# A change to a kernel

A Trainium2 kernel in Tile. Each change is traced through the code before it is run; then its result is given, and at the end why.

## The inputs

From the reference program:

~~~python
kernel_name = 'mk_flamingo_gated_d4_seqx_r4_766c80'
~~~

The reference program's inputs, by name, type and shape:

~~~text
x: float32 [4, 512, 512]
ctx_1024: float32 [4, 512, 256]
fside_BxSx2_0: float32 [4, 512, 2]
g_xattn: float32 [4]
g_ffn: float32 [4]
L0_xattn_Wq: float32 [512, 512]
L0_xattn_bq: float32 [512]
L0_xattn_Wk: float32 [256, 512]
L0_xattn_bk: float32 [512]
L0_xattn_Wv: float32 [256, 512]
L0_xattn_bv: float32 [512]
L0_xattn_Wkv_dca: float32 [256, 1024]
L0_xattn_bkv_dca: float32 [1024]
L0_xattn_qn_w: float32 [32]
L0_xattn_qn_b: float32 [32]
L0_xattn_kn_w: float32 [32]
L0_xattn_kn_b: float32 [32]
L0_xattn_kn_dca_w: float32 [32]
L0_xattn_kn_dca_b: float32 [32]
L0_xattn_Wo: float32 [512, 512]
L0_xattn_bo: float32 [512]
L0_ffn_up_weight: float32 [2048, 512]
L0_ffn_down_weight: float32 [512, 2048]
L0_ffn_up_scale: float32 [2048]
L0_ffn_down_scale: float32 [512]
L0_ffn_output_scale: float32 [1]
L1_xattn_Wq: float32 [128, 256]
L1_xattn_bq: float32 [128]
L1_xattn_Wk: float32 [128, 256]
L1_xattn_bk: float32 [128]
L1_ffn_weight: int8 [512, 512]
L1_ffn_w_scale: float32 [512, 1]
L1_ffn_bias: float32 [512]
L2_xattn_in_proj_w: float32 [512, 256]
L2_xattn_conv_w: float32 [512, 4]
L2_xattn_conv_b: float32 [512]
L2_xattn_x_proj_w: float32 [48, 512]
L2_xattn_dt_proj_w: float32 [512, 16]
L2_xattn_dt_proj_b: float32 [512]
L2_xattn_A_log: float32 [512, 16]
L2_xattn_D: float32 [512]
L2_ffn_gate_w: float32 [8, 512]
L2_ffn_w_gate: float32 [8, 512, 352]
L2_ffn_w_up: float32 [8, 512, 352]
L2_ffn_w_down: float32 [8, 352, 512]
L3_xattn_Wq: float32 [512, 512]
L3_xattn_Wkv: float32 [256, 1024]
L3_xattn_Wout: float32 [512, 512]
L3_xattn_bout: float32 [512]
L3_ffn_Wsh_up: float32 [2, 512, 256]
L3_ffn_Wsh_down: float32 [2, 256, 512]
L3_ffn_Wrt_up: float32 [16, 512, 256]
L3_ffn_Wrt_down: float32 [16, 256, 512]
L3_ffn_W_router: float32 [512, 16]
~~~

## The kernel

This version passes the check below. Parts that the changes do not touch are left out, as marked.

~~~python
import math
from contextlib import ExitStack, contextmanager
import concourse.bass as bass
import concourse.tile as tile
from concourse import mybir
from concourse.masks import make_identity
from concourse._compat import with_exitstack
F32 = mybir.dt.float32
BF16 = mybir.dt.bfloat16
F16 = mybir.dt.float16
I8 = mybir.dt.int8
I32 = mybir.dt.int32
U32 = mybir.dt.uint32
AF = mybir.ActivationFunctionType
ALU = mybir.AluOpType
AX = mybir.AxisListType
P = 128
NB = 4
S = 512
D = 512
DC = D // P
TB = S // P
NT = NB * TB
CTX = 256
CC = CTX // P
class Behind:
    def __init__(self):
        self.waiting = []
    def __call__(self, f, *args, more=False):
        if not more:
            self.end()
        self.waiting.append((f, args))
# ... lines 33 to 36 left out
class Net:
    def __init__(self, ctx, tc, a):
        self.nc, self.tc, self.a = tc.nc, tc, a
        self.last = None
        nc = self.nc
        self.const = ctx.enter_context(tc.tile_pool(name="const", bufs=1))
        self.dp = ctx.enter_context(
            tc.tile_pool(name="rows", bufs=1, space=bass.MemoryType.DRAM)
        )
        self.gx = self.const.tile([P, 4], F32, name="gx")
        self.gf = self.const.tile([P, 4], F32, name="gf")
# ... lines 48 to 50 left out
        for b in range(NB):
            for t in range(b * TB, (b + 1) * TB):
                xt = self.const.tile([P, D], F32, name=f"x_{t}")
                nc.scalar.dma_start(xt, a["x"][t * P : (t + 1) * P, :])
                self.x.append(xt)
        self.ident = self.const.tile([P, P], F32, name="ident")
        make_identity(nc, self.ident)
        self.tri = self.const.tile([P, P], F32, name="tri")
        nc.gpsimd.memset(self.tri, 1.0)
        nc.gpsimd.affine_select(
            out=self.tri, in_=self.tri, pattern=[[1, P]], compare_op=ALU.is_gt, fill=0.0,
            base=0, channel_multiplier=-1,
# ... lines 63 to 72 stand in the diff
        for e in (1e-5, 1e-6):
            t = self.const.tile([P, 1], F32, name=f"eps{len(self.eps)}")
            nc.gpsimd.memset(t, e)
            self.eps[e] = t
        nc.scalar.activation(self.gx, self.gx, AF.Tanh)
        nc.scalar.activation(self.gf, self.gf, AF.Tanh)
    @contextmanager
    def pools(self, **bufs):
        with ExitStack() as stack:
            for name, n in bufs.items():
                space = {"space": bass.MemoryType.PSUM} if name[0:2] == "ps" else {}
# ... lines 84 to 100 stand in the diff
            t, self.a["ctxT"][:, b * S : (b + 1) * S].rearrange("(c p) n -> p c n", p=P)
        )
        return t
    def w(self, name):
        return self.wp.tile([P, 2048], F32, tag="w", name=name)
    def u(self, name):
        return self.up.tile([P, 2048], F32, tag="u", name=name)
    def t(self, name):
        return self.tp.tile([P, 512], F32, tag="t", name=name)
    def s(self, name, n, key=None, dtype=F32):
        return self.sp.tile([P, n], dtype, tag=key or name, name=name)
    def mm(self, name):
        return self.ps1.tile([P, 512], F32, tag="mm", name=name)
    def sc(self, name):
        return self.ps2.tile([P, 2, 512], F32, tag="sc", name=name)
    def bcast(self, name, src):
        t = self.bp.tile([P, 512], F32, tag="bc", name=name)
        self.nc.sync.dma_start(t, src.partition_broadcast(P))
        return t
    def evict(self, i, out, in_):
        if i % 2:
# ... lines 122 to 128 stand in the diff
        mv = mv.rearrange("p (t k) -> p t k", k=2)
        for i, x in enumerate(tiles):
            st = self.s(f"st_{name}_{i}", 6, "st")
# ... lines 132 to 139 stand in the diff
        mv, rs = self.lnstats(name, tiles)
        outs = []
        for i, x in enumerate(tiles):
            xl = out[:, i, :] if out is not None else self.t(f"xl_{name}_{i}")
            nc.vector.tensor_scalar(
                xl, x, mv[:, i, 0:1], rs[:, i : i + 1], op0=ALU.subtract, op1=ALU.mult
# ... lines 146 to 154 stand in the diff
            for i in range(TB):
                nc.tensor.transpose(
                    pt[:, i * P : (i + 1) * P], xl[i][:, c * P : (c + 1) * P], self.ident
                )
            self.evict(c, xT[:, c, :], pt)
        return xT
    def transposed(self, name, src, dst, i=0, tied=False):
        pt = self.mm(f"ptr_{name}")
        for c in range(4):
            ins = self.nc.tensor.transpose(
                pt[:, c * P : (c + 1) * P], src[:, c * P : (c + 1) * P], self.ident
            ).ins
            if tied:
                self.tie(ins)
        self.evict(i, dst, pt.rearrange("p (c n) -> p c n", c=4))
    def chain(self, out, pairs, tied=False):
        for i, (l, r) in enumerate(pairs):
            ins = self.nc.tensor.matmul(
                out, lhsT=l, rhs=r, start=(i == 0), stop=(i == len(pairs) - 1)
            ).ins
            if tied:
                self.tie(ins)
    def tie(self, ins):
        if self.last is not None:
            self.tc.add_manual_dep(
                ins, self.last.name,
                mybir.DependencyInfo(mybir.DependencyClass.NoSync, mybir.DependencyReason.DATA),
                reason="order of products",
            )
        self.last = ins
    def together(self, products, after=()):
        tc = self.tc
        for i, (out, l, r, flags) in enumerate(products):
            with ExitStack() as stack:
                if i:
                    stack.enter_context(tc.high_priority())
                ins = self.nc.tensor.matmul(out, lhsT=l, rhs=r, **flags).ins
            self.tie(ins)
            for other in after if i == 0 else ():
                tc.add_manual_dep(
                    ins, other.name,
                    mybir.DependencyInfo(mybir.DependencyClass.Sync, mybir.DependencyReason.DATA),
                    reason="start together",
                )
    def s0(self):
        nc, a = self.nc, self.a
        H, HD, M, ND = 16, 32, 496, 16
# ... lines 202 to 206 left out
        wo = self.w("s0_wo").rearrange("p (c n) -> p c n", c=DC)
# ... lines 208 to 215 left out
        bo = self.bcast("s0_bo", a["s0_bo"])
# ... lines 217 to 254 left out
        def squares(name, src, va, rows=P):
# ... lines 256 to 258 left out
        def normed(name, v, va, rows=P):
# ... lines 260 to 264 left out
        stats, made = {}, {}
# ... lines 266 to 296 left out
            def turned(k, y, dst, wi):
                pt = self.sc(f"s0_pt{k}_{b}_{y}").rearrange("p i (g n) -> p i g n", g=4)
                for i in range(2):
                    for g in range(4):
                        lo = (2 * y + i) * 512 + g * P
                        nc.tensor.transpose(pt[:, i, g, :], room[k][:, lo : lo + P], self.ident)
                for i in range(2):
                    lo = (2 * y + i) * P
                    nc.scalar.activation(
                        dst[:, :, lo : lo + P], pt[:, i], AF.Identity,
                        scale=nw[:, wi : wi + 1], bias=nw[:, wi + 1 : wi + 2],
                    )
            def xT(y):
                if y == 0:
                    mv, rs = stats[b]
                    room["xl"] = []
                    for i, x in enumerate(xs):
                        xl = self.t(f"s0_xl_{b}_{i}")
                        nc.vector.tensor_scalar(
                            xl, x, mv[:, i, 0:1], rs[:, i : i + 1], op0=ALU.subtract, op1=ALU.mult
                        )
                        room["xl"].append(xl)
                    room["xT"] = self.u(f"s0_xT_{b}").rearrange("p (c n) -> p c n", c=DC)
                pt = self.sc(f"s0_ptx_{b}_{y}")
                for i in range(2):
                    for t in range(TB):
                        nc.tensor.transpose(
                            pt[:, i, t * P : (t + 1) * P],
                            room["xl"][t][:, (2 * y + i) * P : (2 * y + i + 1) * P],
                            self.ident,
                        )
                self.evict(y, room["xT"][:, 2 * y : 2 * y + 2, :], pt)
# ... lines 329 to 462 left out
                pt = self.ps2.tile([P, TB * P], BF16, tag="sc", name=f"s0_ptm_{b}_{g}")
# ... lines 464 to 501 left out
        behind, later = Behind(), Behind()
# ... lines 503 to 553 left out
        def flush(what):
            last, what.waiting = what.waiting, []
# ... lines 556 to 563 left out
        for _ in range(LEAD):
            parts, freed, after = next(beside)
            self.together(parts, freed)
            after()
        for b in range(NB):
# ... lines 569 to 572 left out
            for g in range(4):
                for k in range(TB):
                    n = min(P, M - k * P)
                    prs = [None, None]
                    for i in (1, 0):
                        pl = self.ps4.tile([P, 2, S], F32, tag="pl", name=f"pl_s0_{b}_{g}_{k}_{i}")
                        parts, less = [], []
                        for j in (2 * i, 2 * i + 1):
                            rows = slice(32 * j, 32 * (j + 1))
                            out = pl[0:n, j % 2, :]
                            parts.append((
                                out, kT[rows, g, k * P : k * P + n], qT[rows, g, :],
                                dict(start=True, stop=False),
                            ))
                            less.append((
                                out, ones16[rows, 0:n], maxT[b, g][rows, :],
                                dict(start=False, stop=True),
                            ))
                        more, freed, after = next(beside, None) or ([], [], None)
                        self.together(parts + more, freed)
                        self.together(less)
                        prs[i] = self.up.tile(
                            [P, 2, S], F32, tag="pr", name=f"pr_s0_{b}_{g}_{k}_{i}", bufs=4
                        )
                        nc.scalar.activation(prs[i][0:n], pl[0:n], AF.Exp)
                        if after:
                            after()
                        flush((later, behind)[i])
                        if i == 1:
                            behind(weigh, b, g, k, prs, more=True)
                        slot += 1
# ... lines 604 to 611 stand in the diff
    def residual(self, t, r, gate):
        return self.nc.vector.scalar_tensor_tensor(
            self.x[t], r, gate, self.x[t], op0=ALU.mult, op1=ALU.add
        )
    def s1(self, states, aside):
# ... lines 617 to 619 left out
        for c in range(DC):
# ... lines 621 to 623 left out
            wu.append(t)
        wd = []
        for c in range(4):
# ... lines 627 to 632 left out
            wd.append(v)
# ... lines 634 to 644 left out
        def down(i, f2, hT):
            if f2 == 0:
                accs[i] = [self.mm(f"s1_acc_{i}_{t}") for t in range(HT)]
            for j in range(2):
                f = 2 * f2 + j
                for t in range(HT):
                    ins = nc.tensor.matmul(
                        accs[i][t],
                        lhsT=hT[:, j, t * P : (t + 1) * P],
                        rhs=wd[f // 4][:, f % 4, :],
                        start=(f == 0),
                        stop=(f == FC - 1),
                    ).ins
                    self.tie(ins)
            if f2 == FC // 2 - 1:
                for t in range(HT):
                    r = self.t(f"s1_r_{i}_{t}")
                    nc.vector.tensor_tensor(r, accs[i][t], ds, op=ALU.mult)
                    self.residual(i * HT + t, r, self.gf[:, 0:1])
# ... lines 664 to 731 left out
        MAGIC = 1.5 * 2.0**23
# ... lines 733 to 737 left out
        bias = self.bcast("s3_bias", a["s3_bias"])
# ... lines 739 to 757 left out
                pt = self.ps1.tile([P, 512], BF16, tag="mm", name=f"s3_pt_{b}_{t}")
# ... lines 759 to 772 left out
    def states(self):
# ... lines 774 to 796 left out
        rows = [
            {k: self.dp.tile([n, S], F32, name=f"s4_{k}_{b}") for k, n in names} for b in range(NB)
        ]
# ... lines 800 to 885 left out
        for piece in pieces(0):
# ... lines 887 to 906 left out
        waiting, done, rest = None, None, None
        for b in range(NB):
            todo = pieces(b + 1) if b + 1 < NB else []
            for e in range(EC):
                dl, du = (row(k, b, e) for k in ("dl", "du"))
                y = self.psb.tile([P, 2, S], F32, tag="y", name=f"s4_y_{b}_{e}")
                for n in range(0, N, 2):
# ... lines 914 to 920 left out
                    if done:
                        rest = channels_done(*done)
                        done = None
                    if n == 6:
                        u = row("u", b, e)
                    if n == N - 2:
                        done = b, e, u, y
                    if todo and n % 6 == 2:
                        todo.pop(0)()
                    yield
        summed(*waiting)
        channels_done(*done)()
    def s4(self, aside):
        nc = self.nc
        EC = DC
        for b in range(NB):
# ... lines 937 to 941 left out
            self.ln(f"s4_{b}", self.x[b * TB : (b + 1) * TB], out=g)
            nc.scalar.activation(g4, g4, AF.Silu)
            for e in range(EC):
                nc.vector.tensor_tensor(g[:, e, :], g[:, e, :], y[:, e, :], op=ALU.mult)
            for t in range(TB):
                pt = self.mm(f"s4_pt_{b}_{t}")
                for e in range(EC):
                    nc.tensor.transpose(
# ... lines 950 to 960 stand in the diff
                self.chain(
                    pr[:, t * E : (t + 1) * E],
                    [
                        (xT[:, c, (t % TB) * P : (t % TB + 1) * P], wr[:, c, :])
                        for c in range(DC)
                    ],
                )
        three = lambda v: v.rearrange("p (t e) -> p t e", e=E)
        wide = lambda v: v.unsqueeze(2).to_broadcast([P, NT, E])
        down = self.const.tile([P, E], F32, name=f"{name}_down")
        for e in range(E):
            nc.gpsimd.memset(down[:, e : e + 1], float(E - e))
        down = down.unsqueeze(1).to_broadcast([P, NT, E])
        big = lambda k: self.sp.tile([P, NT * E], F32, tag=f"top_{k}", name=f"{name}_{k}", bufs=1)
        row = lambda k: self.sp.tile([P, NT], F32, tag=f"row_{k}", name=f"{name}_{k}", bufs=1)
        p, q = three(big("p")), three(big("q"))
        m = row("m")
        nc.vector.tensor_reduce(m, three(pr[:, 0 : NT * E]), axis=AX.X, op=ALU.max, negate=True)
        nc.vector.tensor_tensor(p, three(pr[:, 0 : NT * E]), wide(m), op=ALU.add)
        nc.scalar.activation(p, p, AF.Exp)
        nc.vector.tensor_reduce(m, p, axis=AX.X, op=ALU.add)
        nc.vector.reciprocal(m, m)
        nc.vector.tensor_tensor(p, p, wide(m), op=ALU.mult)
        hots, tops = [], []
        for i in range(2):
            top = self.const.tile([P, NT], F32, name=f"{name}_top{i}")
            nc.vector.tensor_reduce(top, p, axis=AX.X, op=ALU.max)
            nc.vector.tensor_tensor(q, p, wide(top), op=ALU.is_equal)
            nc.vector.tensor_tensor(q, q, down, op=ALU.mult)
            nc.vector.tensor_reduce(m, q, axis=AX.X, op=ALU.max)
            hot = three(big(f"hot{i}"))
            nc.vector.tensor_tensor(hot, q, wide(m), op=ALU.is_equal)
            if i == 0:
                nc.vector.scalar_tensor_tensor(p, hot, -2.0, p, op0=ALU.mult, op1=ALU.add)
            hots.append(hot)
            tops.append(top)
        return hots, tops, m, wide
# ... lines 998 to 1002 left out
    def places(self, name, hots, E):
        nc = self.nc
        blocks = self.sorted[name][0]
        MAGIC = 1.5 * 2.0**23
        t3 = lambda v: v.rearrange("p (t e) -> p t e", e=E)
        tmp = lambda k, n: self.sp.tile([P, n], F32, tag=f"pl_{k}", name=f"{name}_{k}", bufs=1)
        room = self.u(f"{name}_room")
        hot, keep, cnt, upto = (room[:, 256 * k : 256 * k + NT * E] for k in range(4))
        nc.vector.tensor_tensor(t3(hot), hots[0], hots[1], op=ALU.add)
        before = self.mm(f"{name}_before")[:, 0 : NT * E]
        inside = self.mm(f"{name}_inside")[:, 0 : NT * E]
        nc.tensor.matmul(before, lhsT=self.tri, rhs=hot, start=True, stop=True)
# ... lines 1015 to 1021 left out
        nc.vector.tensor_tensor_scan(upto, keep, cnt, 0.0, op0=ALU.mult, op1=ALU.add)
# ... lines 1023 to 1026 left out
        nc.vector.tensor_scalar(nb, nb, MAGIC, None, op0=ALU.add)
        nc.vector.tensor_scalar(nb, nb, -MAGIC, None, op0=ALU.add)
        end = tmp("end", E)
        nc.vector.tensor_tensor_scan(
            end, self.ones[:, 0:E], nb, 0.0, op0=ALU.mult, op1=ALU.add
        )
        js = tmp("js", blocks)
        nc.gpsimd.iota(
            js, pattern=[[1, blocks]], base=0, channel_multiplier=0,
            allow_small_or_imprecise_dtypes=True,
        )
        le = room[:, 1024 : 1024 + blocks * E].rearrange("p (j e) -> p j e", e=E)
        nc.vector.tensor_tensor(
            le,
            end.unsqueeze(1).to_broadcast([P, blocks, E]),
            js.unsqueeze(2).to_broadcast([P, blocks, E]),
            op=ALU.is_le,
        )
        of = tmp("of", blocks)
        nc.vector.tensor_reduce(of, le, axis=AX.X, op=ALU.add)
        ofi = self.sp.tile([P, blocks], I32, tag="pl_ofi", name=f"{name}_ofi", bufs=1)
        nc.vector.tensor_scalar(ofi, of, float(E - 1), None, op0=ALU.min)
        nc.vector.tensor_tensor(nb, end, nb, op=ALU.subtract)
        nc.vector.tensor_scalar(nb, nb, float(P), None, op0=ALU.mult)
        nc.vector.tensor_tensor(upto, upto, cnt, op=ALU.subtract)
        nc.vector.tensor_tensor(
            u3, u3, nb.unsqueeze(2).to_broadcast([P, E, NT]), op=ALU.add
        )
# ... lines 1055 to 1147 stand in the diff
            wg, wu = (
                w[:, k * DC * I : (k + 1) * DC * I].rearrange("p (c n) -> p c n", c=DC)
                for k in range(2)
            )
            wd = w[:, 8 * I :].rearrange("p (c n) -> p c n", c=3)
            nc.sync.dma_start(wg, a["s5_wg"][one].rearrange("e (c p) n -> p (e c) n", p=P))
            nc.sync.dma_start(wu, a["s5_wu"][one].rearrange("e (c p) n -> p (e c) n", p=P))
            nc.sync.dma_start(
                wd[:, 0:2, :], a["s5_wd"][one, 0 : 2 * P].rearrange("e (c p) n -> p (e c) n", p=P)
            )
            nc.sync.dma_start(
                wd[0 : I - 2 * P, 2:3, :], a["s5_wd"][one, 2 * P : I].rearrange("e p n -> p e n")
            )
            pg = self.sc(f"pg_s5_{j}")
            for i, ww in enumerate((wg, wu)):
                for k, (lo, n) in enumerate(parts):
                    self.chain(
                        pg[0:n, i, k * P : (k + 1) * P],
                        [(ww[:, c, lo : lo + n], xT[:, c, :]) for c in range(DC)],
                        tied=True,
                    )
            g = self.t(f"g_s5_{j}")
            last = parts[2][1]
            for rows, cols in ((P, slice(0, 2 * P)), (last, slice(2 * P, 3 * P))):
                nc.scalar.activation(g[0:rows, cols], pg[0:rows, 0, cols], AF.Silu)
                nc.vector.tensor_tensor(
                    g[0:rows, cols], g[0:rows, cols], pg[0:rows, 1, cols], op=ALU.mult
                )
            return g, wd
        def down(j, got):
            g, wd = got
            po = self.mm(f"s5_po_{j}")
            self.chain(
                po, [(g[0:n, k * P : (k + 1) * P], wd[0:n, k, :]) for k, (_, n) in enumerate(parts)],
# ... lines 1182 to 1189 stand in the diff
        x = ps.rearrange("p (m h k) -> p m h k", m=2, h=H)
        cos, sin = (v[:, t, :].unsqueeze(1).to_broadcast([P, H, 8]) for v in self.trig)
        for i in range(2):
            tmp = self.t(f"rt_{name}_{i}")[:, 0 : H * 8].rearrange("p (h k) -> p h k", h=H)
            dst = out[:, :, 8 * i : 8 * i + 8]
            nc.vector.tensor_tensor(tmp, x[:, 1, :, :], (sin, cos)[i], op=ALU.mult)
            nc.vector.tensor_tensor(dst, x[:, 0, :, :], (cos, sin)[i], op=ALU.mult)
            nc.vector.tensor_tensor(dst, dst, tmp, op=(ALU.subtract, ALU.add)[i])
    def padded(self, name, n, fill):
        rooms = [
            self.rp.tile([P, 32, 32], F32, tag=f"r{i}", name=f"{name}_r{i}", bufs=1)
            for i in range(n)
        ]
        for r in rooms:
            self.nc.gpsimd.memset(r[:, :, 16:32], 0.0)
            if fill:
                self.nc.gpsimd.memset(r[:, :, 16:17], fill)
        return rooms
    def headsT(self, name, r, put):
        v = r.rearrange("p (g h) k -> p g (h k)", g=8)
        pt = self.sc(f"pt_{name}")
# ... lines 1211 to 1215 left out
        put(pt)
    VW = 32 * 17 + 15
    def keys(self):
        nc, a = self.nc, self.a
        H, HD, VW = 32, 16, self.VW
        pos = self.const.tile([P, NT, 2], F32, name="s6_pos")
        nc.sync.dma_start(pos, a["pos"].rearrange("(t p) k -> p t k", p=P))
        fr = self.const.tile([P, 4], F32, name="s6_fr")
# ... lines 1224 to 1228 left out
        MAGIC = 1.5 * 2.0**23
# ... lines 1230 to 1264 left out
        last = None
# ... lines 1266 to 1294 left out
    def s6(self):
        nc, a = self.nc, self.a
        H, HD, VW = 32, 16, self.VW
        wq = self.w("s6_wq").rearrange("p (c n) -> p c n", c=DC)
        wo = self.w("s6_wo").rearrange("p (c n) -> p c n", c=DC)
        nc.sync.dma_start(wq, a["s6_wq"].rearrange("(c p) n -> p c n", p=P))
        bo = self.bcast("s6_bo", a["s6_bo"])
# ... lines 1302 to 1306 left out
        made, stats = {}, {}
# ... lines 1308 to 1313 left out
        def pieces(b):
            kT, qT = halves("kT", b), halves("qT", b)
            va = self.vp.tile([P, TB, VW], F32, tag="v", name=f"s6_v_{b}")
            made[b] = kT, qT, va
            for y in range(2):
                nc.sync.dma_start(kT[y], self.k6[b][:, 4 * y : 4 * y + 4, :])
            nc.sync.dma_start(va, self.v6[b].rearrange("(k p) n -> p k n", p=P))
            xs = self.x[b * TB : (b + 1) * TB]
            room = {}
            cols = lambda k: slice(k * P, (k + 1) * P)
            def xT(y):
                if y == 0:
                    mv, rs = stats[b]
                    room["xl"] = []
                    for i, x in enumerate(xs):
                        xl = self.t(f"s6_xl_{b}_{i}")
                        nc.vector.tensor_scalar(
                            xl, x, mv[:, i, 0:1], rs[:, i : i + 1], op0=ALU.subtract, op1=ALU.mult
                        )
                        room["xl"].append(xl)
                    room["xT"] = self.up.tile([P, DC, S], F32, tag="xT", name=f"s6_xT_{b}")
                pt = self.sc(f"s6_ptx_{b}_{y}")
                for i in range(2):
                    for t in range(TB):
                        nc.tensor.transpose(
                            pt[:, i, cols(t)], room["xl"][t][:, cols(2 * y + i)], self.ident
# ... lines 1340 to 1348 stand in the diff
                        nc.scalar.copy(
# ... lines 1350 to 1356 stand in the diff
                    out.append(lambda t=t: queryT(t - 1))
            return out + [lambda: None, lambda: queryT(TB - 1)]
        def maxima():
            freed = []
            def turn(b, g):
                qT = made[b][1][g // 4]
                pt = self.mm(f"s6_ptm_{b}_{g}")
# ... lines 1364 to 1371 left out
            for b in range(NB):
                kT, qT = made[b][0:2]
                for g in range(8):
                    for t in range(TB):
                        for y in range(2):
# ... lines 1377 to 1379 left out
                            ps = self.sc(f"ps_s6_{b}_{g}_{t}_{y}")
                            parts = []
                            for i in range(2):
                                rows = slice(32 * (2 * y + i), 32 * (2 * y + i + 1))
# ... lines 1384 to 1389 left out
                            def after(ps=ps, dst=top[g % 2][:, t, 2 * y : 2 * y + 2, 16:17]):
                                with self.tc.high_priority():
                                    i = nc.vector.tensor_reduce(
                                        dst, ps, axis=AX.X, op=ALU.max, negate=True
# ... lines 1394 to 1398 left out
        behind, later = Behind(), Behind()
        avs, o4s = {}, {}
        def flush(what):
            last, what.waiting = what.waiting, []
# ... lines 1403 to 1422 left out
        def norm(b, g, oT):
            if g == 0:
                o4s[b] = self.up.tile([P, TB, D], F32, tag="o", name=f"s6_o_{b}")
            po = self.mm(f"s6_pt_{b}_{g}")
            for t in range(TB):
                ts = slice(t * P, (t + 1) * P)
                nc.tensor.transpose(po[:, ts], oT[:, ts], self.ident)
            v = po.rearrange("p (t h k) -> p t h k", t=TB, h=4)
            ri = self.s(f"s6_ri_{b}_{g}", 16, "s6_ri")
            ri = ri.rearrange("p (t h k) -> p t h k", t=TB, h=4)
            nc.vector.reciprocal(ri, v[:, :, :, 16:17])
            nc.vector.tensor_tensor(
                o4s[b][:, :, 64 * g : 64 * (g + 1)].rearrange("p t (h d) -> p t h d", d=HD),
                v[:, :, :, 0:16],
                ri.to_broadcast([P, TB, 4, HD]),
# ... lines 1438 to 1441 left out
        def project(b, t):
            oT = self.t(f"s6_oTT_{b}_{t}").rearrange("p (c n) -> p c n", c=DC)
            self.transposed(f"s6_o_{b}_{t}", o4s[b][:, t, :], oT, 1)
            behind(projected, b, t, oT, more=True)
            if t < TB - 1:
                behind(project, b, t + 1, more=True)
        def projected(b, t, oT):
            po = self.mm(f"s6_po_{b}_{t}")
            self.chain(po, [(oT[:, c, :], wo[:, c, :]) for c in range(DC)])
# ... lines 1451 to 1463 stand in the diff
            self.together(parts, freed)
            after()
        for b in range(NB):
            kT, qT, _ = made[b]
            todo = pieces(b + 1) if b + 1 < NB else []
            room, count = 64 - LEAD - 2, len(todo)
            slot = 0
            for g in range(8):
                y, gi = g // 4, g % 4
                for k in range(TB):
                    prs = [None, None]
                    for i in (1, 0):
                        pl = self.ps4.tile([P, 2, S], F32, tag="pl", name=f"pl_s6_{b}_{g}_{k}_{i}")
                        parts = []
                        for j in (2 * i, 2 * i + 1):
                            rows = slice(32 * j, 32 * (j + 1))
                            parts.append((
                                pl[:, j % 2, :],
                                kT[y][rows, gi, k * P : (k + 1) * P],
                                qT[y][rows, gi, :],
                                dict(start=True, stop=True),
                            ))
                        more, freed, after = next(beside, None) or ([], [], None)
                        self.together(parts + more, freed)
                        prs[i] = self.up.tile(
                            [P, 2, S], F32, tag="pr", name=f"pr_s6_{b}_{g}_{k}_{i}", bufs=4
                        )
                        nc.scalar.activation(prs[i], pl, AF.Exp)
                        if after:
                            after()
# ... lines 1494 to 1499 left out
                        while i == 0 and todo and (count - len(todo)) * room < slot * count:
                            todo.pop(0)()
            assert not todo
        while behind.waiting or later.waiting:
            flush(later)
            flush(behind)
    def s7(self):
        nc, a = self.nc, self.a
# ... lines 1508 to 1519 stand in the diff
            wd = w[:, 1024:2048].rearrange("p (c n) -> p c n", c=2)
            nc.sync.dma_start(wu, up.rearrange("e (c p) n -> p (e c) n", p=P))
            nc.sync.dma_start(wd, dn.rearrange("e (c p) n -> p (e c) n", p=P))
            return wu, wd
        for e in range(ESH):
            wu, wd = weights(f"sh{e}", a["s7_su"][e : e + 1], a["s7_sd"][e : e + 1])
            for b in range(NB):
                ph = self.sc(f"s7_ph_{e}_{b}")
                for i in range(2):
                    self.chain(
                        ph[:, i, :],
                        [(wu[:, c, i * P : (i + 1) * P], xT[b][:, c, :]) for c in range(DC)],
                    )
                hT = []
                for i in range(2):
                    h = self.t(f"s7_h_{e}_{b}_{i}")
                    nc.scalar.activation(h, ph[:, i, :], AF.Gelu)
                    hT.append(h)
                for t in range(TB):
                    po = self.mm(f"s7_po_{e}_{b}_{t}")
                    self.chain(
                        po, [(hT[i][:, t * P : (t + 1) * P], wd[:, i, :]) for i in range(2)]
                    )
                    self.residual(b * TB + t, po, self.gf[:, 3:4])
        def up(j, xb):
            one = bass.ds(self.expert(ofi, j, ERT), 1)
            wu, wd = weights(f"rt{j}", a["s7_ru"][one], a["s7_rd"][one])
            ph = self.mm(f"s7_ph_{j}")
            for i in range(2):
                self.chain(
                    ph[:, i * P : (i + 1) * P],
                    [(wu[:, c, i * P : (i + 1) * P], xb[:, c, :]) for c in range(DC)],
                    tied=True,
# ... lines 1553 to 1555 left out
            return h, wd
        def down(j, got):
            h, wd = got
            po = self.mm(f"s7_pb_{j}")
            self.chain(
# ... lines 1561 to 1568 stand in the diff
    with net.pools(
        gp=1, cp=1, wp=3, kq=2, vp=2, up=3, bp=3, tp=6, sp=2, ps4=1, ps2=2, ps1=1
    ):
        net.s0()
    with net.pools(cp=2, wp=8, up=2, bp=1, tp=8, sp=2, gp=1, qp=3, ps1=4, psb=1):
        states = net.states()
# ... lines 1575 to 1579 left out
        net.s1(states, aside)
        for _ in states:
            pass
    with net.pools(cp=2, kp=1, rp=1, wp=8, bp=2, tp=10, sp=2, ps2=2, ps1=4):
        keys = net.keys()
        def aside(n):
            with tc.high_priority(offset=-400):
                for _ in range(n):
                    next(keys, None)
        net.s2(aside)
        net.s3(aside)
# ... lines 1591 to 1601 stand in the diff
def lay_out(i):
    import numpy as np
    i = {k: np.asarray(v) for k, v in i.items()}
    flat = lambda k: i[k].reshape(-1, i[k].shape[-1])
    kv = lambda v: np.moveaxis(v.reshape(-1, 16, 2, 32), 2, 1).reshape(-1, 1024)
# ... lines 1607 to 1675 left out
~~~

## The check

Each version is built for the chip and then run in the instruction-level simulator with its race detector on. The run must end, and the outputs must be finite and agree with the reference within bounds. A version can fail by a data race, a semaphore race, a deadlock, NaN or inf, wrong values, a read of memory that it has not written, or a refusal by the build. The simulator fills memory that was never written with NaN and refuses most reads of bytes that still belong to an earlier tile. Tile gives a tile its slot at its first write; tiles of one tag take their slots in the order in which the code first writes them, while other ready work may be reordered; a deadlock over slots is found when the kernel is built.

## Change 1, to the kernel above

~~~diff
--- before.py
+++ after.py
@@ -63,10 +63,23 @@
         )
         self.ones = self.const.tile([P, P], F32, name="ones")
         nc.gpsimd.memset(self.ones, 1.0)
+        self.pcol = self.const.tile([P, 1], F32, name="pcol")
+        nc.gpsimd.iota(
+            self.pcol, pattern=[[0, 1]], base=0, channel_multiplier=1,
+            allow_small_or_imprecise_dtypes=True,
+        )
+        self.fill = self.const.tile([P, 1], F32, name="fill")
+        nc.vector.tensor_scalar(self.fill, self.pcol, float(2 * NT * P), None, op0=ALU.add)
+        self.iota = self.const.tile([P, P], F32, name="iota")
+        nc.gpsimd.iota(
+            self.iota, pattern=[[1, P]], base=0, channel_multiplier=0,
+            allow_small_or_imprecise_dtypes=True,
+        )
         self.sorted = {}
         for name, blocks in (("s5", NT * 2 + 7), ("s7", NT * 2 + 15)):
-            rows = [self.dp.tile([blocks * P, D], F32, name=f"{name}_{k}") for k in ("xs", "ys")]
-            self.sorted[name] = (blocks, *rows)
+            xs = self.dp.tile([NT * P, D], F32, name=f"{name}_xs")
+            ys = self.dp.tile([(2 * NT + blocks) * P, D], F32, name=f"{name}_ys")
+            self.sorted[name] = (blocks, xs, ys)
         self.ident16 = self.const.tile([P, P], BF16, name="ident16")
         nc.vector.tensor_copy(self.ident16, self.ident)
         self.eps = {}
@@ -84,17 +97,6 @@
                 p = self.tc.tile_pool(name=name, bufs=n, reuse_waits="tile", **space)
                 setattr(self, name, stack.enter_context(p))
             yield
-    def fill(self, row, after):
-        for blocks, xs, _ in self.sorted.values():
-            i = self.nc.gpsimd.dma_start(
-                xs.rearrange("(j p) n -> p j n", p=P),
-                row.unsqueeze(1).to_broadcast([P, blocks, D]),
-            )
-            self.tc.add_manual_dep(
-                i.ins, after.name,
-                mybir.DependencyInfo(mybir.DependencyClass.Sync, mybir.DependencyReason.DATA),
-                reason="after the first loads",
-            )
     def context(self, name, b):
         t = self.cp.tile([P, CC, S], F32, tag="ctx", name=f"ctx_{name}_{b}")
         self.nc.sync.dma_start(
@@ -122,7 +124,7 @@
             self.nc.scalar.copy(out, in_)
         else:
             self.nc.vector.tensor_copy(out, in_)
-    def lnstats(self, name, tiles, key=""):
+    def lnstats(self, name, tiles, key="", root=True):
         nc = self.nc
         n = len(tiles)
         mv = self.s(f"mv_{name}", 2 * n, f"mv{n}{key}")
@@ -132,8 +134,20 @@
             nc.vector.bn_stats(st, x)
             nc.vector.bn_aggr(mv[:, i, :], st)
         rs = self.s(f"rs_{name}", n, f"rs{n}{key}")
-        nc.scalar.activation(rs, mv[:, :, 1], AF.Sqrt, bias=self.eps[1e-5])
-        nc.vector.reciprocal(rs, rs)
+        if root:
+            nc.scalar.activation(rs, mv[:, :, 1], AF.Sqrt, bias=self.eps[1e-5])
+            nc.vector.reciprocal(rs, rs)
+            return mv, rs
+        v, y = self.s(f"nv_{name}", n, "nv"), self.s(f"ny_{name}", n, "ny")
+        nc.vector.tensor_scalar(v, mv[:, :, 1], 1e-5, None, op0=ALU.add)
+        ints = rs.bitcast(I32)
+        nc.vector.tensor_scalar(ints, v.bitcast(I32), 1, None, op0=ALU.logical_shift_right)
+        nc.vector.tensor_scalar(ints, ints, -1, 0x5F3759DF, op0=ALU.mult, op1=ALU.add)
+        for _ in range(4):
+            nc.vector.tensor_tensor(y, rs, rs, op=ALU.mult)
+            nc.vector.tensor_tensor(y, y, v, op=ALU.mult)
+            nc.vector.tensor_scalar(y, y, -0.5, 1.5, op0=ALU.mult, op1=ALU.add)
+            nc.vector.tensor_tensor(rs, rs, y, op=ALU.mult)
         return mv, rs
     def ln(self, name, tiles, out=None):
         nc = self.nc
@@ -146,9 +160,13 @@
             )
             outs.append(xl)
         return outs
-    def lnT(self, name, b, out=None, room=None):
+    def lnT(self, name, b, rows=None, room=None):
         nc = self.nc
-        xl = self.ln(name, self.x[b * TB : (b + 1) * TB], out=out)
+        xl = self.ln(name, self.x[b * TB : (b + 1) * TB])
+        if rows is not None:
+            for i in range(TB):
+                t = b * TB + i
+                nc.sync.dma_start(rows[t * P : (t + 1) * P, :], xl[i])
         xT = (room or self.u)(f"xT_{name}").rearrange("p (c n) -> p c n", c=DC)
         for c in range(DC):
             pt = self.mm(f"pt_{name}_{c}")
@@ -604,8 +622,6 @@
                         while todo and (count - len(todo)) * room < slot * count:
                             todo.pop(0)()
             assert not todo
-            if b == 0:
-                self.fill(bo, self.last)
         while behind.waiting:
             flush(behind)
             flush(later)
@@ -950,11 +966,11 @@
                         pt[:, e * P : (e + 1) * P], g[:, e, t * P : (t + 1) * P], self.ident
                     )
                 self.residual(b * TB + t, pt, self.gx[:, 2:3])
-    def top2(self, name, xl, wr, E, keep=None):
+    def top2(self, name, wr, E, keep=None):
         nc = self.nc
         pr = self.mm(f"{name}_pr")
         for b in range(NB):
-            xT = self.lnT(f"{name}_{b}", b, out=xl[b])
+            xT = self.lnT(f"{name}_{b}", b, rows=self.sorted[name][1])
             if keep is not None:
                 keep.append(xT)
             for t in range(b * TB, (b + 1) * TB):
@@ -1055,93 +1071,134 @@
         nc.vector.tensor_tensor(
             t3(hot), t3(before), upto.rearrange("p (e t) -> p t e", t=NT), op=ALU.add
         )
-        out = []
+        at, blk = tmp("at", 2 * NT), tmp("blk", 2 * NT)
         for i in range(2):
             nc.vector.tensor_tensor(hots[i], hots[i], t3(hot), op=ALU.mult)
-            at = tmp(f"at{i}", NT)
-            nc.vector.tensor_reduce(at, hots[i], axis=AX.X, op=ALU.add)
-            ati = self.const.tile([P, NT], I32, name=f"{name}_ati{i}")
-            nc.vector.tensor_copy(ati, at)
-            out.append(ati)
-        return out, ofi
-    def scatter(self, name, rows, places):
-        nc, tc = self.nc, self.tc
-        xs = self.sorted[name][1]
-        done = []
-        for t in range(NT):
-            for ati in places:
-                i = nc.gpsimd.indirect_dma_start(
-                    out=xs,
-                    out_offset=bass.IndirectOffsetOnAxis(ap=ati[:, t : t + 1].bitcast(U32), axis=0),
-                    in_=rows[t],
-                    in_offset=None,
-                )
-                for other in done:
-                    tc.declare_no_dep(i.ins, other.ins, reason="no two scatters write the same row")
-                done.append(i)
-    def block(self, name, j):
-        if j % 4 == 0:
-            self.rows = self.u(f"{name}_xb_{j}").rearrange("p (k n) -> p k n", k=4)
-            n = min(4, self.sorted[name][0] - j)
-            self.nc.gpsimd.dma_start(
-                self.rows[:, 0:n, :],
-                self.sorted[name][1][j * P : (j + n) * P, :].rearrange("(k p) n -> p k n", p=P),
-            )
-        xT = self.t(f"{name}_xbT_{j}").rearrange("p (c n) -> p c n", c=DC)
-        self.transposed(f"{name}_xb_{j}", self.rows[:, j % 4, :], xT, 1, tied=True)
-        return xT
-    def blocks(self, name, up, down):
+            nc.vector.tensor_reduce(
+                at[:, i * NT : (i + 1) * NT], hots[i], axis=AX.X, op=ALU.add
+            )
+        base = tmp("base", blocks)
+        nc.vector.tensor_scalar(base, js, float(P), self.fill, op0=ALU.mult, op1=ALU.add)
+        nc.vector.tensor_scalar(
+            blk, at, 1.0 / P, -0.5 + 0.5 / P, op0=ALU.mult, op1=ALU.add
+        )
+        nc.vector.tensor_scalar(blk, blk, MAGIC, None, op0=ALU.add)
+        nc.vector.tensor_scalar(blk, blk, -MAGIC, None, op0=ALU.add)
+        nc.vector.scalar_tensor_tensor(at, blk, -float(P), at, op0=ALU.mult, op1=ALU.add)
+        inv = self.mm(f"{name}_inv")[:, 0 : 3 * blocks]
+        for i in range(2):
+            ts = slice(i * NT, (i + 1) * NT)
+            one = self.op.tile([P, NT, P], BF16, tag="one", name=f"{name}_one{i}")
+            what = self.op.tile([P, NT, 3, blocks], BF16, tag="what", name=f"{name}_what{i}")
+            nc.vector.tensor_tensor(
+                one,
+                self.iota.unsqueeze(1).to_broadcast([P, NT, P]),
+                at[:, ts].unsqueeze(2).to_broadcast([P, NT, P]),
+                op=ALU.is_equal,
+            )
+            nc.vector.tensor_tensor(
+                what[:, :, 0, :],
+                js.unsqueeze(1).to_broadcast([P, NT, blocks]),
+                blk[:, ts].unsqueeze(2).to_broadcast([P, NT, blocks]),
+                op=ALU.is_equal,
+            )
+            nc.vector.tensor_scalar(
+                what[:, :, 1, :], what[:, :, 0, :], self.pcol, None, op0=ALU.mult
+            )
+            nc.vector.tensor_tensor(
+                what[:, :, 2, :],
+                what[:, :, 0, :],
+                self.iota[:, ts].unsqueeze(2).to_broadcast([P, NT, blocks]),
+                op=ALU.mult,
+            )
+            for t in range(NT):
+                nc.tensor.matmul(
+                    inv,
+                    lhsT=one[:, t, :],
+                    rhs=what[:, t].rearrange("p a j -> p (a j)"),
+                    start=(i == 0 and t == 0),
+                    stop=(i == 1 and t == NT - 1),
+                )
+        inv = inv.rearrange("p (a j) -> p a j", a=3)
+        row, num = tmp("row", blocks), tmp("num", 3 * blocks)
+        num = num.rearrange("p (a j) -> p a j", a=3)
+        nc.vector.tensor_copy(num, inv)
+        nc.vector.tensor_tensor(row, num[:, 0, :], base, op=ALU.mult)
+        nc.vector.tensor_tensor(row, base, row, op=ALU.subtract)
+        nc.vector.tensor_tensor(row, row, num[:, 1, :], op=ALU.add)
+        nc.vector.scalar_tensor_tensor(
+            row, num[:, 2, :], float(P), row, op0=ALU.mult, op1=ALU.add
+        )
+        to, fr = (
+            self.sp.tile([P, blocks], I32, tag=f"pl_{k}", name=f"{name}_{k}", bufs=1)
+            for k in ("to", "from")
+        )
+        nc.vector.tensor_copy(to, row)
+        nc.vector.tensor_scalar(fr, to, NT * P - 1, None, op0=ALU.bitwise_and)
+        return (fr, to), ofi
+    def fetch(self, name, j, fr):
+        t = self.bp.tile([P, D], F32, tag="xb", name=f"{name}_xb_{j}", bufs=5)
+        self.nc.gpsimd.indirect_dma_start(
+            out=t,
+            out_offset=None,
+            in_=self.sorted[name][1],
+            in_offset=bass.IndirectOffsetOnAxis(ap=fr[:, j : j + 1].bitcast(U32), axis=0),
+        )
+        return t
+    def blocks(self, name, places, up, down):
         n = self.sorted[name][0]
-        xT, h = self.block(name, 0), None
+        fr, to = places
+        rows, done = {}, []
+        def turned(j):
+            for k in range(j, min(j + 4, n)):
+                if k not in rows:
+                    rows[k] = self.fetch(name, k, fr)
+            xT = self.t(f"{name}_xbT_{j}").rearrange("p (c n) -> p c n", c=DC)
+            self.transposed(f"{name}_xb_{j}", rows.pop(j), xT, 1, tied=True)
+            return xT
+        def put(j, po):
+            y = self.bp.tile([P, D], F32, tag="yb", name=f"{name}_yb_{j}", bufs=3)
+            self.evict(j, y, po)
+            i = self.nc.gpsimd.indirect_dma_start(
+                out=self.sorted[name][2],
+                out_offset=bass.IndirectOffsetOnAxis(ap=to[:, j : j + 1].bitcast(U32), axis=0),
+                in_=y,
+                in_offset=None,
+            )
+            for other in done:
+                self.tc.declare_no_dep(i.ins, other.ins, reason="rows of their own")
+            done.append(i)
+        xT, h = turned(0), None
         for j in range(n):
             got = up(j, xT)
             if j + 1 < n:
-                xT = self.block(name, j + 1)
+                xT = turned(j + 1)
             if h is not None:
-                self.put(name, j - 1, down(j - 1, h))
+                put(j - 1, down(j - 1, h))
             h = got
-        self.put(name, n - 1, down(n - 1, h))
+        put(n - 1, down(n - 1, h))
     def expert(self, ofi, j, E):
         return self.nc.sync.value_load(ofi[0:1, j : j + 1], min_val=0, max_val=E - 1)
-    def put(self, name, j, po):
-        if j % 4 == 0:
-            self.results = self.u(f"{name}_y_{j}").rearrange("p (k n) -> p k n", k=4)
-        self.evict(j, self.results[:, j % 4, :], po)
-        k = j % 4
-        if k == 3 or j == self.sorted[name][0] - 1:
-            self.nc.gpsimd.dma_start(
-                self.sorted[name][2][(j - k) * P : (j + 1) * P, :].rearrange(
-                    "(k p) n -> p k n", p=P
-                ),
-                self.results[:, 0 : k + 1, :],
-            )
-    def gather(self, name, places, weights, tiles=range(NT)):
-        nc = self.nc
+    def combine(self, name, weights, tiles):
+        ys = self.sorted[name][2][0 : 2 * NT * P, :].rearrange("(i t p) n -> t p i n", i=2, p=P)
         for t in tiles:
-            for i, (ati, w) in enumerate(zip(places, weights)):
-                y = self.t(f"{name}_g_{t}_{i}")
-                nc.gpsimd.indirect_dma_start(
-                    out=y,
-                    out_offset=None,
-                    in_=self.sorted[name][2],
-                    in_offset=bass.IndirectOffsetOnAxis(ap=ati[:, t : t + 1].bitcast(U32), axis=0),
-                )
-                self.residual(t, y, w[:, t : t + 1])
+            y = self.bp.tile([P, 2, D], F32, tag="y2", name=f"{name}_y2_{t}", bufs=self.y2)
+            self.nc.sync.dma_start(y, ys[t])
+            for i, w in enumerate(weights):
+                self.residual(t, y[:, i, :], w[:, t : t + 1])
     def s5(self):
         nc, a = self.nc, self.a
         E, I = 8, 352
         parts = [(0, P), (P, P), (2 * P, I - 2 * P)]
         wr = self.const.tile([P, DC, E], F32, name="s5_wr")
         nc.sync.dma_start(wr, a["s5_wr"].rearrange("(c p) e -> p c e", p=P))
-        xl = [self.w(f"s5_xl_{b}").rearrange("p (t n) -> p t n", t=TB) for b in range(NB)]
-        hots, tops, m, wide = self.top2("s5", xl, wr, E)
+        hots, tops, m, wide = self.top2("s5", wr, E)
         nc.vector.tensor_tensor(m, tops[0], tops[1], op=ALU.add)
         nc.vector.reciprocal(m, m)
         for top in tops:
             nc.vector.tensor_tensor(top, top, m, op=ALU.mult)
         wt = self.gated("s5", hots, tops, m, self.gf[:, 2:3])
         places, ofi = self.places("s5", hots, E)
-        self.scatter("s5", [xl[t // TB][:, t % TB, :] for t in range(NT)], places)
         def up(j, xT):
             one = bass.ds(self.expert(ofi, j, E), 1)
             w = self.ep.tile([P, 8 * I + 3 * 512], F32, tag="e", name=f"s5_w_{j}")
@@ -1182,8 +1239,8 @@
                 tied=True,
             )
             return po
-        self.blocks("s5", up, down)
-        self.chosen = places, wt
+        self.blocks("s5", places, up, down)
+        self.wt5 = wt
     def rope(self, name, ps, t, out):
         nc = self.nc
         H = 32
@@ -1340,9 +1397,17 @@
                         )
                 nc.scalar.copy(room["xT"][:, 2 * y : 2 * y + 2, :], pt)
             def query(t):
-                pq = self.mm(f"s6_pq_{b}_{t}")
+                if b:
+                    pq = self.mm(f"s6_pq_{b}_{t}")
+                else:
+                    pq = self.sc(f"s6_pq_{b}_{t}")[:, 0, :]
                 self.chain(pq, [(room["xT"][:, c, cols(t)], wq[:, c, :]) for c in range(DC)])
                 self.rope(f"q_{b}_{t}", pq, b * TB + t, ropes[t % 2])
+            def results():
+                self.combine("s5", self.wt5, range(b * TB, (b + 1) * TB))
+                stats[b] = self.lnstats(
+                    f"s6_{b}", self.x[b * TB : (b + 1) * TB], f"s6{b}", root=False
+                )
             def queryT(t):
                 def put(pt):
                     for y in range(2):
@@ -1350,7 +1415,7 @@
                             qT[y][:, :, cols(t)], pt[:, y, :].rearrange("p (g n) -> p g n", g=4)
                         )
                 self.headsT(f"s6q_{b}_{t}", ropes[t % 2], put)
-            out = [lambda: xT(0), lambda: xT(1)]
+            out = [results, lambda: xT(0), lambda: xT(1)]
             for t in range(TB):
                 out.append(lambda t=t: query(t))
                 if t:
@@ -1451,13 +1516,9 @@
             rr = self.t(f"s6_rr_{b}_{t}")
             nc.vector.tensor_tensor(rr, po, bo, op=ALU.add)
             self.residual(b * TB + t, rr, self.gx[:, 3:4])
-        for b in range(NB):
-            self.gather("s5", *self.chosen, range(b * TB, (b + 1) * TB))
-            stats[b] = self.lnstats(f"s6_{b}", self.x[b * TB : (b + 1) * TB], b)
-            if b == 0:
-                for piece in pieces(0):
-                    piece()
-                nc.sync.dma_start(wo, a["s6_wo"].rearrange("(c p) n -> p c n", p=P))
+        for piece in pieces(0):
+            piece()
+        nc.sync.dma_start(wo, a["s6_wo"].rearrange("(c p) n -> p c n", p=P))
         beside = maxima()
         for _ in range(LEAD):
             parts, freed, after = next(beside)
@@ -1508,12 +1569,10 @@
         ESH, ERT, I = 2, 16, 256
         wr = self.const.tile([P, DC, ERT], F32, name="s7_wr")
         nc.sync.dma_start(wr, a["s7_wr"].rearrange("(c p) e -> p c e", p=P))
-        xl = [self.w(f"s7_xl_{b}").rearrange("p (t n) -> p t n", t=TB) for b in range(NB)]
         xT = []
-        hots, tops, m, wide = self.top2("s7", xl, wr, ERT, keep=xT)
+        hots, tops, m, wide = self.top2("s7", wr, ERT, keep=xT)
         wt = self.gated("s7", hots, tops, m, self.gf[:, 3:4])
         places, ofi = self.places("s7", hots, ERT)
-        self.scatter("s7", [xl[t // TB][:, t % TB, :] for t in range(NT)], places)
         def weights(name, up, dn):
             w = self.w(f"s7_w_{name}")
             wu = w[:, 0:1024].rearrange("p (c n) -> p c n", c=DC)
@@ -1561,8 +1620,8 @@
                 po, [(h[:, i * P : (i + 1) * P], wd[:, i, :]) for i in range(2)], tied=True
             )
             return po
-        self.blocks("s7", up, down)
-        self.gather("s7", places, wt)
+        self.blocks("s7", places, up, down)
+        self.combine("s7", wt, range(NT))
 @with_exitstack
 def kernel_body(ctx: ExitStack, tc: tile.TileContext, a: dict, out: bass.AP):
     net = Net(ctx, tc, a)
@@ -1591,11 +1650,13 @@
         net.s4(aside)
         for _ in keys:
             pass
-    with net.pools(wp=4, ep=4, up=6, tp=7, sp=2, ps2=2, ps1=4):
+    net.y2 = 2
+    with net.pools(op=1, ep=4, bp=1, up=3, tp=8, sp=2, ps2=2, ps1=4):
         net.s5()
     with net.pools(wp=2, kq=4, vp=2, up=1, rp=1, tp=8, bp=1, sp=2, ps4=1, ps2=2, ps1=1):
         net.s6()
-    with net.pools(wp=8, up=7, tp=12, sp=2, ps2=2, ps1=4):
+    net.y2 = 4
+    with net.pools(op=1, wp=6, bp=1, up=6, tp=8, sp=2, ps2=2, ps1=4):
         net.s7()
     for t in range(NT):
         tc.nc.sync.dma_start(out[t * P : (t + 1) * P, :], net.x[t])
~~~

### Trace

1. Hunks in order.
- `__init__`: new const tiles `pcol`, `fill` (4096 + p), `iota`; DRAM `xs` becomes [2048, 512], `ys` [(32 + blocks)·128, 512], blocks 39 and 47.
- Method `fill` and its call in s0 removed.
- `lnstats`: `root=False` branch, a VectorE inverse square root; tags `nv`, `ny`.
- `lnT`, `top2`: `xl` now from tag `t`, stored to `xs` by `nc.sync`.
- `places`: builds an inverse map with 32 bf16 matmuls into `inv` (tag `mm`); tags `one`, `what` in pool `op`; int32 `to`, `fr`.
- `fetch`, `blocks`, `put`, `combine`: indirect gather (`xb`, 5), indirect scatter (`yb`, 3), plain load (`y2`).
- s5, s7: `xl` rooms and `scatter` dropped.
- s6: `results` becomes the first piece; `pq` from tag `sc` for b = 0.
- Pool sizes for s5, s7; `net.y2`.

2. Are `blk` and the new `at` right? at/128 − 0.5 + 0.5/128, rounded through MAGIC: at = 0 gives −0.496 → 0; at = 127 gives 0.496 → 0; at = 128 gives 0.504 → 1; at = 6015 gives 46.496 → 46. No tie arises, and `at` becomes at − 128·blk in 0..127.

3. Is `inv` exact? For slot (r, j), `one[p,t,r]·what[p,t,a,j]` sums to a hit, to p, and to `iota[:, ts]` = i·16 + t. Values 0..127 and 0..31 are exact in bf16. Width 3·47 = 141 ≤ 512, one bank, `start` only at i = 0, t = 0, all matmuls on the same columns. The Trainium skill, "PSUM — Partial Sum Buffer", asks for exactly this: the first matmul clears the bits, the rest add. `one` and `what` have one slot; i = 1 writes after the i = 0 matmuls finish, which need nothing from i = 1. Tag `mm` holds at most `pr`, `before`, `inside`, `inv`: four of four.

4. Does `row` address what `combine` reads? Filled slot: base − base + p + 128·(16i + t), matching `(i t p) n -> t p i n`. Empty slot: base = 4096 + 128j + r; the last is 4096 + 46·128 + 127 = 10111, below 79·128 = 10112. All destinations are distinct, as the Trainium skill, "DMA: Bandwidth & Descriptors", requires of a scatter, so `declare_no_dep` is truthful. Each token has two slots, so rows 0..4095 are all written. `fr = to & 2047` gives 128t + p for filled slots and some row below 2048 for empty ones; `lnT` writes all 16 tiles of `xs`. That also covers the removed `fill`, which existed for unscattered rows. aside, the blocks needed lie within 39 and 47: the 4096 slots need at most 32 + (E − 1) blocks.

5. Slots in `blocks`. turned(0) fetches 0..3 and pops 0; turned(1) fetches 4 with 1..3 live; turned(38) fetches none. At most five `xb` live, bufs = 5. Tag `t` in s5: four `xl` in `lnT`, then `xT` twice and `g` twice, under 8. In s7 the four kept `xT` plus `room` take 5 of 6 `u` slots. Tag `w`: one tile per shared expert and one per block, two or three live of 6.

6. SBUF space per partition. Const is 32 KiB of x plus roughly 5 KiB.
- s5: ep 4 × 17408 B = 68 KiB, up 24, tp 16, op 4096 + 3744 B, bp `xb` 10 + `yb` 6: about 132 + `sp` + const ≈ 175 KiB.
- s7: wp 48, up 48, tp 16, op 8.5, bp 10 + 6 + `y2` 16: 152.5 + 37 + `sp` ≈ 196 KiB, under about 208.
- s6 gains `y2` 2 × 4 KiB = 8 KiB and small tags. Known parts: wp 16, vp 2 × 8944 B, up `pr` 16 + `xT` 8 + `o` 8, rp at least 8, tp 16, bp 2 + 8, const 37: about 137 KiB. The `kq` shape in `halves` is left out, so the total cannot be formed.

7. s6 order. `results` is a piece of b and precedes `xT(0)`, which reads `stats[b]`. For b + 1 it pops during attention of b, touches `x[b+1]` only, and comes before `projected(b+1)`. `wt5` is read across pools as `chosen` was; `gated` is left out. `y2` with two slots: load t, two residuals, release. `pq = sc[:, 0, :]` is one bank, read by `rope` with one PSUM input per op; query(1) and queryT(0) need two `sc` slots, of 2. `todo` grows by one piece; the `while` pops until popped·room ≥ slot·count, which drains it once slot reaches room, below 64. Whether `maxima` asks for `qT` of b + 1 before it is traced depends on lines left out; `queryT(3)` remains the last piece, finished near slot = room.

8. Newton seed values. `ints` is `rs` viewed as int32, written by the shift before any read. The Trainium skill, "DVE: scalar operands, raw-bit mode, write accounting and state across instructions", states that logical shifts are exact in raw-bit mode and that the ALU is otherwise fp32. For v = 1: 0x3F800000 >> 1 = 0x1FC00000; 0x5F3759DF − that = 0x3F7759DF ≈ 0.966. In fp32 the result near 1.06e9 is off by at most about 128 counts, 1.5e-5 relative, and fits int32. Four steps take 3.4 % → 1.7e-3 → 4.5e-6 → rounding. v ≥ 1e-5 stays positive, so no NaN. `y` and `v` are written before use.

9. Operand legality. The shift and `bitwise_and` are int32 to int32 with a single op. `tensor_scalar(base, js, 128.0, self.fill)` mixes an immediate and a [P, 1] pointer, one pointer only. All SBUF inputs start at partition 0. `is_equal` writes bf16 to SBUF; `what[:, t]` is contiguous, 117 or 141 columns. The matmuls have bf16 on both sides and an fp32 PSUM output. The mult/add on int32 with integer immediates is new; the Trainium skill does not say whether the build accepts it.

10. DRAM ordering. `xs` and `ys` are pool tiles. Each `fetch` names the whole of `xs` as input after 16 plain stores; `combine` reads `ys[0:4096 rows]` after scatters whose `out` names the whole tensor. Only scatter-to-scatter edges are removed; the read in `combine` is traced after all of them and keeps its own dependencies, just as the old `block` load followed the chain of no-dep scatters with `out=xs`. Padding rows of `ys` are written but never read, and `combine` slices them off. Index tiles `fr`, `to` are written by VectorE before the first `fetch` is traced.

11. Weighing. No printed line shows a fault. The riskiest new access is `combine`'s load of `ys[t]`, closed by `row = base − hit·base + p + 128·tile` covering rows 0..4095 and by `out=self.sorted[name][2]` naming the tile. Residual risks, in order: a build refusal (s6 space, integer immediates), a slot deadlock in s6 through unseen lines, a race on the no-dep scatters. The forecast is a pass.

Verdict before the run: it passes the check (chance of passing: 66 in 100).

### Result

The version passed the check.

## Why change 1 passed

A near version failed with a data race:

~~~text
RaceCondition: Single-core race (core 0)
WRITE(s5_ys_114) without proper synchronization with prior op WRITE(s5_ys_114) that updates DMASW0_49 to 160, but this WRITE only waited on DMASW0_49 >= 144. Both are SDMA packets (numbered per (queue, engine) ring, over the whole run, in the order their producers registered them): prior is packet #72 on SWDGE queue 0 (qPoolDynamic) engine 11; current is packet #74 on SWDGE queue 0 (qPoolDynamic) engine 11: same ring (engine 11), but no packet from #72 up to (not including) #74 carries DMB or WB, and a bit on the later packet itself orders nothing before it. Remedy: DMB or WB on the earlier pa [cut]
[cut]
~~~

From that version to this one (the hunks that bear on the fault; one other is left out):

~~~diff
--- before.py
+++ after.py
@@ -69,10 +69,6 @@
             allow_small_or_imprecise_dtypes=True,
         )
-        self.fill = self.const.tile([P, 2], F32, name="fill")
-        for i, sign in enumerate((1.0, -1.0)):
-            nc.vector.tensor_scalar(
-                self.fill[:, i : i + 1], self.pcol, sign, sign * 2 * NT * P,
-                op0=ALU.mult, op1=ALU.add,
-            )
+        self.fill = self.const.tile([P, 1], F32, name="fill")
+        nc.vector.tensor_scalar(self.fill, self.pcol, float(2 * NT * P), None, op0=ALU.add)
         self.iota = self.const.tile([P, P], F32, name="iota")
         nc.gpsimd.iota(
@@ -83,5 +79,5 @@
         for name, blocks in (("s5", NT * 2 + 7), ("s7", NT * 2 + 15)):
             xs = self.dp.tile([NT * P, D], F32, name=f"{name}_xs")
-            ys = self.dp.tile([(2 * NT + 1) * P, D], F32, name=f"{name}_ys")
+            ys = self.dp.tile([(2 * NT + blocks) * P, D], F32, name=f"{name}_ys")
             self.sorted[name] = (blocks, xs, ys)
         self.ident16 = self.const.tile([P, P], BF16, name="ident16")
@@ -1082,4 +1078,6 @@
                 at[:, i * NT : (i + 1) * NT], hots[i], axis=AX.X, op=ALU.add
             )
+        base = tmp("base", blocks)
+        nc.vector.tensor_scalar(base, js, float(P), self.fill, op0=ALU.mult, op1=ALU.add)
         nc.vector.tensor_scalar(
             blk, at, 1.0 / P, -0.5 + 0.5 / P, op0=ALU.mult, op1=ALU.add
@@ -1126,7 +1124,6 @@
         num = num.rearrange("p (a j) -> p a j", a=3)
         nc.vector.tensor_copy(num, inv)
-        nc.vector.tensor_scalar(
-            row, num[:, 0, :], self.fill[:, 1:2], self.fill[:, 0:1], op0=ALU.mult, op1=ALU.add
-        )
+        nc.vector.tensor_tensor(row, num[:, 0, :], base, op=ALU.mult)
+        nc.vector.tensor_tensor(row, base, row, op=ALU.subtract)
         nc.vector.tensor_tensor(row, row, num[:, 1, :], op=ALU.add)
         nc.vector.scalar_tensor_tensor(
~~~

The easiest place to break was the indirect scatter in `put`. Every pair of scatters is freed by `declare_no_dep(i.ins, other.ins, reason="rows of their own")`, so no dependency on `ys` orders them, and the code must keep their destination rows disjoint, empty slots included.

`base = js·128 + fill` does this. An empty slot (r, j) goes to row 4096 + 128j + r, and `ys` is sized `(2 * NT + blocks) * P`. For s5 the last such row is 4096 + 38·128 + 127 = 9087 of 9088 rows; for s7 it is 10111 of 10112. Filled slots cancel `base` and take 128·(16i + t) + p, each of rows 0..4095 once.

The near version had one spare block, `(2 * NT + 1) * P`, and formed `row` from `fill[:, 1:2]` and `fill[:, 0:1]`: an empty slot went to 4096 + r whatever j. Two blocks with an empty slot at the same r wrote one row. The message reports WRITE(s5_ys_114) against WRITE(s5_ys_114), packets #72 and #74, both on the SWDGE queue; the scatters in `put` are the only printed writers of `ys`.

The rule comes from the message: two unordered writes of the same bytes are a race. The message adds that both packets share one ring (engine 11) and that, with no DMB or WB between them, this does not order them. `combine` never reads those rows; their effect on a chip was not run.

The trace in hindsight. The forecast was right. Step 4 decided it: it gave empty slots the row 4096 + 128j + r, checked 10111 against 10112, and tied distinct rows to `declare_no_dep`. Its citation covers duplicates within one scatter; the near failure lay between two scatters. Step 11 named `combine`'s load as riskiest and ranked the scatter race last, yet that is where the near version failed.

Steps 6 and 7 rested on left-out lines (`halves`, `gated`, `maxima`); step 10 assumed how dependencies are tracked. The pass settles the s6 space, the s6 slots and the integer immediates for the build and simulator, nothing for the chip.

To carry over. When indirect scatters into one DRAM tile are freed with `declare_no_dep`, compute the destination row of padding slots as well as of real ones, and check that it differs from one scatter to the next and fits the tile.
